# A change to a kernel

A Trainium2 kernel in Tile for eight cores. Each change is traced through the code before it is run; then its result is given, and at the end why.

## The inputs

From the reference program:

~~~python
kernel_name = 'mk_flamingo_gated_d1_seqx_r4_0173ec'
~~~

The reference program's inputs, by name, type and shape, before any split over the cores:

~~~text
x: bfloat16 [4, 512, 256]
ctx_1024: bfloat16 [4, 512, 256]
g_xattn: bfloat16 [1]
g_ffn: bfloat16 [1]
L0_xattn_Wq: bfloat16 [256, 256]
L0_xattn_bq: bfloat16 [256]
L0_xattn_Wk: bfloat16 [256, 256]
L0_xattn_bk: bfloat16 [256]
L0_xattn_Wv: bfloat16 [256, 256]
L0_xattn_bv: bfloat16 [256]
L0_xattn_Wo: bfloat16 [256, 256]
L0_xattn_bo: bfloat16 [256]
L0_ffn_w_router: bfloat16 [256, 8]
L0_ffn_fc1_w: bfloat16 [8, 256, 512]
L0_ffn_fc2_w: bfloat16 [8, 256, 256]
L0_ffn_gate_w: bfloat16 [256, 512]
L0_ffn_up_w: bfloat16 [256, 512]
L0_ffn_down_w: bfloat16 [512, 256]
~~~

## The kernel

This version passes the check below.

~~~python
from contextlib import ExitStack
from concourse import mybir
from concourse.masks import make_identity
import concourse.bass as bass
AF = mybir.ActivationFunctionType
ALU = mybir.AluOpType
AX = mybir.AxisListType
ET = mybir.EngineType
BF = mybir.dt.bfloat16
F32 = mybir.dt.float32
F32R = mybir.dt.float32r
SAFE = 280.0
def input_shard_spec():
    return {
        "x": (("core_a", "core_b"), "hbm", None),
        "ctx_1024": (("core_a", "core_b"), None, None),
    }
def kernel(tc, ins, outs):
    nc = tc.nc
    out = outs[0]
    with (
        tc.sbuf_pool(name="const", bufs=1) as cst,
        tc.sbuf_pool(name="work", bufs=2) as wk,
        tc.sbuf_pool(name="pp", bufs=8) as ppool,
        tc.psum_pool(name="ps_m", bufs=2) as ps_m,
        tc.psum_pool(name="ps_o", bufs=1) as ps_o,
        tc.psum_pool(name="ps_y", bufs=1) as ps_y,
        ExitStack() as late,
    ):
        early = ExitStack()
        ps_s = early.enter_context(tc.psum_pool(name="ps_s", bufs=2))
        x_sb = cst.tile([128, 2, 256], BF, name="x_sb")
        c_sb = cst.tile([128, 4, 256], BF, name="c_sb")
        w_sb = {n: cst.tile([128, 2, 256], BF, name=n) for n in ("Wk", "Wq", "Wv", "Wo")}
        def wload(eng, n):
            eng.dma_start(out=w_sb[n][:], in_=ins["L0_xattn_" + n][:, :].rearrange("(t p) d -> p t d", p=128))
        def wload_half(eng, n, t):
            eng.dma_start(out=w_sb[n][:, t, :], in_=ins["L0_xattn_" + n][t * 128:(t + 1) * 128, :])
        xv = ins["x"][0].rearrange("(t p) d -> t p d", p=128)
        cv = ins["ctx_1024"][0].rearrange("(t p) d -> p t d", p=128)
        rows = cst.tile([1, 4, 256], BF, name="rows")
        def row_load(i, n):
            nc.sync.dma_start(out=rows[:, i, :], in_=ins["L0_xattn_" + n][None, :])
        nc.sync.dma_start(out=x_sb[:, 0, :], in_=xv[0])
        wload_half(nc.scalar, "Wk", 0)
        nc.sync.dma_start(out=c_sb[:, 0:2, :], in_=cv[:, 0:2])
        wload_half(nc.scalar, "Wq", 0)
        nc.scalar.preload_act_table(AF.Exp)
        nc.sync.dma_start(out=c_sb[:, 2:4, :], in_=cv[:, 2:4])
        row_load(0, "bq")
        wload_half(nc.sync, "Wk", 1)
        wload_half(nc.sync, "Wq", 1)
        wload(nc.sync, "Wv")
        nc.sync.dma_start(out=x_sb[:, 1, :], in_=xv[1])
        row_load(1, "bv")
        row_load(2, "bo")
        grow = cst.tile([1, 2], BF, name="grow")
        nc.sync.dma_start(out=grow[:, 0:1], in_=ins["g_xattn"][None, :])
        nc.sync.dma_start(out=grow[:, 1:2], in_=ins["g_ffn"][None, :])
        wload(nc.sync, "Wo")
        wr = cst.tile([128, 2, 8], BF, name="wr")
        nc.sync.dma_start(out=wr[:], in_=ins["L0_ffn_w_router"][:, :].rearrange("(t p) e -> p t e", p=128))
        gate = cst.tile([128, 2, 512], BF, name="gate")
        up = cst.tile([128, 2, 512], BF, name="up")
        down = cst.tile([128, 4, 256], BF, name="down")
        fc1 = cst.tile([128, 8, 2, 512], BF, name="fc1")
        fc2 = cst.tile([128, 8, 2, 256], BF, name="fc2")
        nc.sync.dma_start(out=gate[:], in_=ins["L0_ffn_gate_w"][:, :].rearrange("(t p) e -> p t e", p=128))
        nc.sync.dma_start(out=up[:], in_=ins["L0_ffn_up_w"][:, :].rearrange("(t p) e -> p t e", p=128))
        nc.sync.dma_start(out=down[:], in_=ins["L0_ffn_down_w"][:, :].rearrange("(t p) e -> p t e", p=128))
        for e in range(0, 8, 2):
            nc.sync.dma_start(out=fc1[:, e:e + 2], in_=ins["L0_ffn_fc1_w"][e:e + 2].rearrange("e (t p) f -> p e t f", p=128))
            nc.sync.dma_start(out=fc2[:, e:e + 2], in_=ins["L0_ffn_fc2_w"][e:e + 2].rearrange("e (t p) f -> p e t f", p=128))
        warm = cst.tile([128, 512], BF, name="warm")
        nc.vector.memset(warm[:], 0.0)
        ident = cst.tile([128, 128], BF, name="ident")
        make_identity(nc, ident[:])
        mhalf = cst.tile([128, 1], F32, name="mhalf")
        nc.vector.memset(mhalf[:], -0.5)
        ones = cst.tile([1, 128], BF, name="ones")
        nc.vector.memset(ones[:], 1.0)
        c256 = cst.tile([128, 128], BF, name="c256")
        nc.vector.memset(c256[:], 1.0 / 256.0)
        vaug = cst.tile([128, 4, 16, 17], BF, name="vaug")
        nc.vector.memset(vaug[:, :, :, 16:17], 1.0)
        vaug2 = cst.tile([128, 4, 2, 2, 8, 17], BF, name="vaug2")
        pw = ps_s.tile([128, 512], F32, name="s")
        for _ in range(5):
            nc.tensor.matmul(pw[:], lhsT=warm[:, 0:128], rhs=warm[:], start=True, stop=True)
        identf = cst.tile([128, 128], F32, name="identf")
        def ln_stats(src, tag):
            st = wk.tile([128, 6], F32, name="st" + tag)
            nc.vector.bn_stats(out=st[:], in_=src)
            return ln_rest(st, tag)
        def ln_rest(st, tag):
            mv = wk.tile([128, 2], F32, name="mv" + tag)
            nc.vector.bn_aggr(out=mv[:], in_=st[:])
            rs = wk.tile([128, 1], F32, name="rs" + tag)
            ve = wk.tile([128, 1], F32, name="ve" + tag)
            nc.vector.tensor_scalar(out=ve[:], in0=mv[:, 1:2], scalar1=1e-5, scalar2=None, op0=ALU.add)
            nc.gpsimd.tensor_tensor(out=rs[:], in0=ve[:], in1=mhalf[:], op=ALU.pow)
            return mv, rs
        def ln_apply(dst, src, mv, rs):
            nc.vector.tensor_scalar(out=dst, in0=src, scalar1=mv[:, 0:1], scalar2=rs[:], op0=ALU.subtract, op1=ALU.mult)
        def transpose_w(pool, tag, dst, src):
            pt = pool.tile([128, 2, 256], BF, name=tag)
            for ib in range(2):
                for ob in range(2):
                    nc.tensor.transpose(pt[:, ib, ob * 128:(ob + 1) * 128], src[:, ob, ib * 128:(ib + 1) * 128], ident[:])
            nc.vector.tensor_copy(out=dst[:], in_=pt[:])
        def transpose_half(pool, tag, dst, src, ob):
            pt = pool.tile([128, 2, 128], BF, name=tag)
            for ib in range(2):
                nc.tensor.transpose(pt[:, ib, :], src[:, ob, ib * 128:(ib + 1) * 128], ident[:])
            nc.vector.tensor_copy(out=dst[:, :, ob * 128:(ob + 1) * 128], in_=pt[:])
        xln = cst.tile([128, 2, 256], BF, name="xln")
        wkT, wqT, wvT = [cst.tile([128, 2, 256], BF, name=n) for n in ("wkT", "wqT", "wvT")]
        woT = cst.tile([128, 2, 256], F32R, name="woT")
        woTb = cst.tile([128, 2, 256], BF, name="woTb")
        ctxT = cst.tile([128, 2, 512], BF, name="ctxT")
        kT = cst.tile([128, 2, 512], BF, name="kT")
        qn = cst.tile([128, 2, 2, 128], BF, name="qn")
        qz = cst.tile([128, 2, 2, 8, 128], BF, name="qz")
        bqc = cst.tile([128, 2], F32, name="bqc")
        cn = cst.tile([128, 2, 2, 8, 16], F32, name="cn")
        def ctx_transpose(hf, pool, tag, copy):
            pt = pool.tile([128, 2, 256], BF, name=tag)
            for ib in range(2):
                for t in range(2):
                    nc.tensor.transpose(pt[:, ib, t * 128:(t + 1) * 128], c_sb[:, 2 * hf + t, ib * 128:(ib + 1) * 128], ident[:])
            copy(out=ctxT[:, :, hf * 256:(hf + 1) * 256], in_=pt[:])
        def xtrans(t, pool, tag, copy=nc.vector.tensor_copy):
            xT = wk.tile([128, 2, 128], BF, name="xT")
            pt = pool.tile([128, 2, 128], BF, name=tag)
            for ib in range(2):
                nc.tensor.transpose(pt[:, ib, :], xln[:, t, ib * 128:(ib + 1) * 128], ident[:])
            copy(out=xT[:], in_=pt[:])
            return xT
        def kproj(b, pool, tag):
            pk = pool.tile([128, 512], F32, name=tag)
            for hf in range(2):
                for ib in range(2):
                    ks = slice(hf * 256, (hf + 1) * 256)
                    nc.tensor.matmul(pk[:, ks], lhsT=wkT[:, ib, b * 128:(b + 1) * 128], rhs=ctxT[:, ib, ks], start=ib == 0, stop=ib == 1)
            return pk
        def qproj(t, b, xT, first=False):
            pq = ps_m.tile([128, 128], F32, name="m")
            for ib in range(2):
                nc.tensor.matmul(pq[:], lhsT=wqT[:, ib, b * 128:(b + 1) * 128], rhs=xT[:, ib, :], start=ib == 0, stop=ib == 1)
            if first:
                nc.vector.scalar_tensor_tensor(
                    out=qz[:, b, t, 0:2, :], in0=pq[:].unsqueeze(1).to_broadcast([128, 2, 128]), scalar=bqc[:, b:b + 1],
                    in1=hfull[:, 0:2, :], op0=ALU.add, op1=ALU.mult)
            nc.vector.tensor_scalar(out=qn[:, b, t, :], in0=pq[:], scalar1=bqc[:, b:b + 1], scalar2=None, op0=ALU.add)
        def qmask(t, b, h, n, eng=nc.vector):
            eng.tensor_tensor(
                out=qz[:, b, t, h:h + n, :], in0=qn[:, b, t:t + 1, :].to_broadcast([128, n, 128]),
                in1=hfull[:, h:h + n, :], op=ALU.mult)
        def vproj(kb):
            pv = ps_m.tile([128, 256], F32, name="m")
            for ib in range(2):
                nc.tensor.matmul(pv[:], lhsT=ctxT[:, ib, kb * 128:(kb + 1) * 128], rhs=wvT[:, ib, :], start=ib == 0, stop=ib == 1)
            nc.vector.tensor_copy(out=vaug[:, kb, :, 0:16], in_=pv[:].rearrange("p (h s) -> p h s", s=16))
        class Att:
            def __init__(self, t):
                self.t = t
                self.p = {}
            def scores(self, i):
                b, h = i // 4, (2 * i) % 8
                s = ps_s.tile([128, 4, 256], F32, name="s")
                for kb in range(4):
                    nc.tensor.matmul(
                        s[:, kb, :], lhsT=kT[:, b, kb * 128:(kb + 1) * 128],
                        rhs=qz[:, b, self.t, h:h + 2, :].rearrange("p h q -> p (h q)"), start=True, stop=True)
                p = ppool.tile([128, 4, 2, 128], BF, name="p")
                nc.scalar.activation(out=p[:].rearrange("p k h q -> p (k h q)"), in_=s[:].rearrange("p k q -> p (k q)"), func=AF.Exp, scale=0.25)
                self.p[i] = p
            def pv(self, i):
                if i == 0:
                    self.po = (ps_y if self.t else ps_o).tile([128, 16, 17], F32, name="y" if self.t else "po")
                p = self.p.pop(i)
                for hh in range(2):
                    h = 2 * i + hh
                    for kb in range(4):
                        nc.tensor.matmul(self.po[:, h, :], lhsT=p[:, kb, hh, :], rhs=vaug[:, kb, h, :], start=kb == 0, stop=kb == 3)
            def normalise(self):
                rc = wk.tile([128, 16], F32, name="rc")
                nc.vector.reciprocal(out=rc[:], in_=self.po[:, :, 16])
                nc.vector.tensor_tensor(
                    out=cn[:, :, self.t], in0=self.po[:, :, 0:16].rearrange("p (b h) s -> p b h s", b=2),
                    in1=rc[:].rearrange("p (b h) -> p b h", b=2).unsqueeze(3).to_broadcast([128, 2, 8, 16]), op=ALU.mult)
        def safe_attention():
            cnv = cn[:].rearrange("p b t h s -> p b (t h) s")
            qzv = qz[:].rearrange("p b t h q -> p b (t h) q")
            vv = vaug2[:].rearrange("p k b t h s -> p k b (t h) s")
            for t in range(2):
                nc.vector.tensor_copy(out=vaug2[:, :, :, t], in_=vaug[:].rearrange("p k (b h) s -> p k b h s", b=2))
            for b in range(2):
                with tc.For_i(0, 16) as i:
                    vh = wk.tile([128, 4, 17], BF, name="vh")
                    nc.vector.tensor_copy(out=vh[:], in_=vv[:, :, b, bass.ds(i, 1), :].rearrange("p k a s -> p k (a s)"))
                    s = ps_m.tile([128, 512], F32, name="m")
                    nc.tensor.matmul(s[:], lhsT=qzv[:, b, bass.ds(i, 1), :].rearrange("p a q -> p (a q)"), rhs=kT[:, b, :], start=True, stop=True)
                    nm = wk.tile([128, 1], F32, name="nm")
                    nc.vector.reduce_max(out=nm[:], in_=s[:], axis=AX.X)
                    nc.vector.tensor_scalar(out=nm[:], in0=nm[:], scalar1=-0.25, scalar2=None, op0=ALU.mult)
                    p = wk.tile([128, 512], BF, name="psafe")
                    nc.scalar.activation(out=p[:], in_=s[:], func=AF.Exp, scale=0.25, bias=nm[:])
                    ptp = ps_m.tile([128, 4, 128], BF, name="m")
                    for kb in range(4):
                        nc.tensor.transpose(ptp[:, kb, :], p[:, kb * 128:(kb + 1) * 128], ident[:])
                    pT = wk.tile([128, 4, 128], BF, name="psafeT")
                    nc.vector.tensor_copy(out=pT[:], in_=ptp[:])
                    po = ps_o.tile([128, 17], F32, name="po")
                    for kb in range(4):
                        nc.tensor.matmul(po[:], lhsT=pT[:, kb, :], rhs=vh[:, kb, :], start=kb == 0, stop=kb == 3)
                    rc = wk.tile([128, 1], F32, name="rcs")
                    nc.vector.reciprocal(out=rc[:], in_=po[:, 16:17])
                    nc.vector.tensor_scalar(out=cnv[:, b, bass.ds(i, 1), :].rearrange("p a s -> p (a s)"), in0=po[:, 0:16], scalar1=rc[:], scalar2=None, op0=ALU.mult)
        tg = cst.tile([128, 2], F32, name="tg")
        borow = cst.tile([1, 256], BF, name="borow")
        wrc = cst.tile([128, 2, 8], F32, name="wrc")
        class Post:
            def __init__(self, t):
                self.t = t
                self.x1 = wk.tile([128, 256], F32, name="x1")
                self.x2T = wk.tile([128, 2, 128], BF, name="x2T")
                self.x2s = wk.tile([128, 8, 2, 128], BF, name="x2s")
                self.se = wk.tile([128, 8], BF, name="se")
            def run(self, copy):
                t, x1, x2T = self.t, self.x1, self.x2T
                ptt = (ps_o if t else ps_m).tile([128, 2, 128], F32, name="po" if t else "m")
                for ib in range(2):
                    nc.tensor.transpose(ptt[:, ib, :], cn[:, ib, t].rearrange("p h s -> p (h s)"), identf[:])
                cT = wk.tile([128, 2, 128], F32R, name="cT")
                nc.vector.tensor_copy(out=cT[:], in_=ptt[:])
                px = ps_m.tile([128, 256], F32, name="m")
                nc.tensor.matmul(px[:], lhsT=ones[:], rhs=borow[:], start=True, stop=False)
                yield
                for ib in range(2):
                    nc.tensor.matmul(px[:], lhsT=cT[:, ib, :], rhs=woT[:, ib, :], start=False, stop=ib == 1)
                nc.vector.scalar_tensor_tensor(out=x1[:], in0=px[:], scalar=tg[:, 0:1], in1=x_sb[:, t, :], op0=ALU.mult, op1=ALU.add)
                mv, rs = ln_stats(x1[:], "b")
                yield
                p1 = ps_m.tile([128, 2, 128], F32, name="m")
                for ib in range(2):
                    nc.tensor.transpose(p1[:, ib, :], x1[:, ib * 128:(ib + 1) * 128], identf[:])
                x1T = wk.tile([128, 2, 128], F32, name="x1T")
                copy(out=x1T[:], in_=p1[:])
                x2 = wk.tile([128, 256], BF, name="x2")
                ln_apply(x2[:], x1[:], mv, rs)
                yield
                pl = ps_m.tile([128, 8], F32, name="m")
                for ib in range(2):
                    nc.tensor.matmul(pl[:], lhsT=x1T[:, ib, :], rhs=wrc[:, ib, :], start=ib == 0, stop=ib == 1)
                p2 = ps_m.tile([128, 2, 128], BF, name="m")
                for ib in range(2):
                    nc.tensor.transpose(p2[:, ib, :], x2[:, ib * 128:(ib + 1) * 128], ident[:])
                nc.vector.tensor_copy(out=x2T[:], in_=p2[:])
                mx = wk.tile([128, 8], F32, name="mx")
                nc.vector.max(out=mx[:], in_=pl[:])
                df = wk.tile([128, 1], F32, name="df")
                nc.vector.tensor_scalar(out=df[:], in0=mx[:, 0:1], scalar1=mx[:, 1:2], scalar2=rs[:], op0=ALU.subtract, op1=ALU.mult)
                th = wk.tile([128, 1], F32, name="th")
                nc.scalar.activation(out=th[:], in_=df[:], func=AF.Tanh, scale=0.5)
                m1 = wk.tile([128, 8], F32, name="m1")
                nc.vector.tensor_scalar(out=m1[:], in0=pl[:], scalar1=mx[:, 0:1], scalar2=None, op0=ALU.is_ge)
                c2 = wk.tile([128, 8], F32, name="c2")
                nc.vector.tensor_scalar(out=c2[:], in0=pl[:], scalar1=mx[:, 1:2], scalar2=0.5, op0=ALU.is_ge, op1=ALU.mult)
                dd = wk.tile([128, 8], F32, name="dd")
                nc.vector.tensor_tensor(out=dd[:], in0=m1[:], in1=c2[:], op=ALU.subtract)
                nc.vector.scalar_tensor_tensor(out=self.se[:], in0=dd[:], scalar=th[:], in1=c2[:], op0=ALU.mult, op1=ALU.add)
            def spread(self, hf, copy, pool=(1, 3)):
                x2T, se = self.x2T, self.se
                sb = wk.tile([128, 4, 128], BF, name="sb")
                pe = ps_o.tile([128, 4, 128], F32, name="po")
                for q in range(4):
                    e = 4 * hf + q
                    nc.tensor.matmul(pe[:, q, :], lhsT=se[:, e:e + 1].to_broadcast([128, 128]), rhs=ident[:], start=True, stop=True)
                copy(out=sb[:], in_=pe[:])
                for q in range(4):
                    e = 4 * hf + q
                    eng = nc.gpsimd if q in pool else nc.vector
                    eng.tensor_tensor(out=self.x2s[:, e], in0=x2T[:], in1=sb[:, q:q + 1, :].to_broadcast([128, 2, 128]), op=ALU.mult)
        class Ffn:
            def __init__(self, post):
                self.post = post
                self.h = {}
            def unit(self, u):
                self.up(u, ps_f.tile([128, 512], F32, name="f")[:])
                self.silu(u)
            def up(self, u, ph):
                po = self.post
                for m in range(4):
                    for ib in range(2):
                        if u < 2:
                            w = (gate if m < 2 else up)[:, ib, u * 256 + (m % 2) * 128:u * 256 + (m % 2 + 1) * 128]
                            r = po.x2T[:, ib, :]
                        else:
                            w = fc1[:, u - 2, ib, m * 128:(m + 1) * 128]
                            r = po.x2T[:, ib, :] if m < 2 else po.x2s[:, u - 2, ib, :]
                        nc.tensor.matmul(ph[:, m * 128:(m + 1) * 128], lhsT=w, rhs=r, start=ib == 0, stop=ib == 1)
                self.h[u] = ph
            def silu(self, u):
                ph = self.h[u]
                sl = wk.tile([128, 256], BF, name="sl", bufs=6)
                nc.scalar.activation(out=sl[:], in_=ph[:, 0:256], func=AF.Silu)
                self.h[u] = (ph, sl)
            def mul(self, u):
                ph, sl = self.h[u]
                h = wk.tile([128, 2, 128], BF, name="h", bufs=12)
                nc.vector.tensor_tensor(out=h[:].rearrange("p a b -> p (a b)"), in0=ph[:, 256:512], in1=sl[:], op=ALU.mult)
                self.h[u] = h
            def fc2(self, u, c=None):
                if u == 0:
                    w = 256 if c is None else 128
                    self.y = getattr(self, "y", {})
                    self.y[c] = (ps_o if c else ps_y).tile([128, w], F32, name="po" if c else "y")
                h = self.h[u]
                for kb in range(2):
                    w = down[:, 2 * u + kb, :] if u < 2 else fc2[:, u - 2, kb, :]
                    if c is not None:
                        w = w[:, c * 128:(c + 1) * 128]
                    nc.tensor.matmul(self.y[c][:], lhsT=h[:, kb, :], rhs=w, start=u == 0 and kb == 0, stop=u == 9 and kb == 1)
            def finish(self, c=None):
                t = self.post.t
                cs = slice(0, 256) if c is None else slice(c * 128, (c + 1) * 128)
                nc.vector.scalar_tensor_tensor(
                    out=mine[t if c is None else t + c][:], in0=self.y[c][:], scalar=tg[:, 1:2], in1=self.post.x1[:, cs], op0=ALU.mult, op1=ALU.add)
        order = ExitStack()
        order.enter_context(tc.manual_schedule(engines={ET.PE, ET.Activation, ET.DVE, ET.Pool}))
        hmask = cst.tile([128, 8], F32, name="hmask")
        nc.vector.tensor_reduce(out=hmask[:], in_=ident[:].rearrange("p (h s) -> p h s", s=16), axis=AX.X, op=ALU.add)
        hfull = cst.tile([128, 8, 128], BF, name="hfull")
        nc.gpsimd.tensor_copy(out=hfull[:], in_=hmask[:].unsqueeze(2).to_broadcast([128, 8, 128]))
        mvA, rsA = ln_stats(x_sb[:, 0, :], "a")
        nc.gpsimd.tensor_copy(out=identf[:], in_=ident[:])
        transpose_half(ps_m, "m", wkT, w_sb["Wk"], 0)
        ln_apply(xln[:, 0, :], x_sb[:, 0, :], mvA, rsA)
        nc.tensor.matmul(pw[:, 0:256], lhsT=warm[:, 0:128], rhs=warm[:, 0:256], start=True, stop=True)
        ctx_transpose(0, ps_y, "y", nc.scalar.copy)
        transpose_half(ps_m, "m", wqT, w_sb["Wq"], 0)
        ctx_transpose(1, ps_o, "po", nc.vector.tensor_copy)
        xT = xtrans(0, ps_m, "m", nc.scalar.copy)
        pbq = ps_y.tile([128, 2], F32, name="y")
        for ib in range(2):
            nc.tensor.matmul(pbq[:, ib:ib + 1], lhsT=rows[:, 0, ib * 128:(ib + 1) * 128], rhs=ones[:, 0:1], start=True, stop=True)
        nc.vector.tensor_copy(out=bqc[:], in_=pbq[:])
        stB = wk.tile([128, 6], F32, name="stB")
        pk0 = kproj(0, ps_s, "s")
        for hf in range(2):
            nc.scalar.copy(out=kT[:, 0, hf * 256:(hf + 1) * 256], in_=pk0[:, hf * 256:(hf + 1) * 256])
        qproj(0, 0, xT, first=True)
        transpose_half(ps_y, "y", wkT, w_sb["Wk"], 1)
        qmask(0, 0, 2, 2)
        transpose_half(ps_m, "m", wqT, w_sb["Wq"], 1)
        qmask(0, 0, 4, 4)
        nc.vector.bn_stats(out=stB[:], in_=x_sb[:, 1, :])
        mvB, rsB = ln_rest(stB, "a")
        A, B = Att(0), Att(1)
        A.scores(0)
        A.scores(1)
        qproj(0, 1, xT)
        transpose_w(ps_m, "m", wvT, w_sb["Wv"])
        pk1 = kproj(1, ps_y, "y")
        nc.vector.tensor_copy(out=kT[:, 1, :], in_=pk1[:])
        qmask(0, 1, 0, 4)
        A.scores(2)
        vproj(0)
        ln_apply(xln[:, 1, :], x_sb[:, 1, :], mvB, rsB)
        A.scores(3)
        vproj(1)
        A.scores(4)
        vproj(2)
        qmask(0, 1, 4, 4)
        A.scores(5)
        xT = xtrans(1, ps_m, "m")
        vproj(3)
        qm = cst.tile([128, 2], F32, name="qm")
        km = cst.tile([128, 2, 2], F32, name="km")
        A.scores(6)
        A.pv(0)
        qproj(1, 0, xT)
        qmask(1, 0, 0, 4)
        qproj(1, 1, xT)
        qmask(1, 0, 4, 4, nc.gpsimd)
        qmask(1, 1, 0, 4, nc.gpsimd)
        qmask(1, 1, 4, 4, nc.gpsimd)
        A.scores(7)
        A.pv(1)
        A.pv(2)
        B.scores(0)
        A.pv(3)
        A.pv(4)
        B.scores(1)
        A.pv(5)
        A.pv(6)
        A.pv(7)
        pb = ps_m.tile([128, 4], F32, name="m")
        for ib in range(2):
            nc.tensor.matmul(pb[:, ib:ib + 1], lhsT=rows[:, 1, ib * 128:(ib + 1) * 128], rhs=ones[:, 0:1], start=True, stop=True)
        nc.tensor.matmul(pb[:, 2:4], lhsT=ones[:], rhs=grow[:], start=True, stop=True)
        bvc = cst.tile([128, 2], BF, name="bvc")
        gc = cst.tile([128, 2], F32, name="gc")
        nc.vector.tensor_copy(out=bvc[:], in_=pb[:, 0:2])
        nc.vector.tensor_copy(out=gc[:], in_=pb[:, 2:4])
        nc.scalar.activation(out=tg[:], in_=gc[:], func=AF.Tanh)
        transpose_w(ps_m, "m", woTb, w_sb["Wo"])
        nc.gpsimd.tensor_copy(out=woT[:], in_=woTb[:])
        B.scores(2)
        A.normalise()
        pbo = ps_m.tile([1, 256], F32, name="m")
        for ib in range(2):
            nc.tensor.matmul(pbo[:], lhsT=bvc[:, ib:ib + 1], rhs=woTb[:, ib, :], start=ib == 0, stop=ib == 1)
        nc.vector.tensor_tensor(out=borow[:], in0=pbo[:], in1=rows[:, 2, :], op=ALU.add)
        pwr = ps_m.tile([128, 8], F32, name="m")
        for ib in range(2):
            nc.tensor.matmul(pwr[:], lhsT=c256[:], rhs=wr[:, ib, :], start=ib == 0, stop=ib == 1)
        for ib in range(2):
            nc.vector.tensor_tensor(out=wrc[:, ib, :], in0=wr[:, ib, :], in1=pwr[:], op=ALU.subtract)
        post = [Post(0), Post(1)]
        ga = post[0].run(nc.vector.tensor_copy)
        B.scores(3)
        B.pv(0)
        next(ga)
        B.scores(4)
        next(ga)
        B.pv(1)
        B.pv(2)
        B.scores(5)
        next(ga)
        B.pv(3)
        B.scores(6)
        next(ga, None)
        B.pv(4)
        fa, fb = Ffn(post[0]), Ffn(post[1])
        B.scores(7)
        fa.up(0, ps_m.tile([128, 512], F32, name="m")[:])
        post[0].spread(0, nc.vector.tensor_copy)
        B.pv(5)
        fa.up(1, ps_m.tile([128, 512], F32, name="m")[:])
        B.pv(6)
        B.pv(7)
        B.normalise()
        post[0].spread(1, nc.vector.tensor_copy, (1, 2, 3))
        early_h = [ps_s.tile([128, 2, 512], F32, name="s") for _ in range(2)]
        gb = post[1].run(nc.scalar.copy)
        fa.silu(0)
        fa.silu(1)
        fa.mul(0)
        for u in range(2, 4):
            fa.up(u, early_h[0][:, u - 2, :])
        next(gb)
        fa.mul(1)
        fa.silu(2)
        fa.silu(3)
        fa.up(4, early_h[1][:, 0, :])
        next(gb)
        fa.mul(2)
        fa.mul(3)
        fa.up(5, early_h[1][:, 1, :])
        fa.silu(4)
        fa.silu(5)
        fa.fc2(0)
        fa.fc2(1)
        early.close()
        ps_f = late.enter_context(tc.psum_pool(name="ps_f", bufs=4, reuse_waits="tile"))
        bm = cst.tile([1, 16], F32, name="bm")
        bms = cst.tile([1, 8, 16], F32, name="bms")
        bx = cst.tile([1, 1], F32, name="bx")
        fl = cst.tile([1, 1], mybir.dt.int32, name="fl")
        qk = cst.tile([128, 2], F32, name="qk")
        def extremes(n):
            if n < 4:
                b, hf = n // 2, n % 2
                o, v = km[:, hf, b:b + 1], kT[:, b, hf * 256:(hf + 1) * 256]
            else:
                o, v = qm[:, n - 4:n - 3], qn[:, n - 4].rearrange("p t q -> p (t q)")
            nc.vector.tensor_reduce(out=o, in_=v, axis=AX.X, op=ALU.max, apply_absolute_value=True)
        def bound2():
            nc.vector.tensor_tensor(out=qk[:], in0=km[:, 0], in1=km[:, 1], op=ALU.max)
            nc.vector.tensor_tensor(out=qk[:], in0=qk[:], in1=qm[:], op=ALU.mult)
            pf = ps_m.tile([1, 2, 8], F32, name="m")
            for b in range(2):
                nc.tensor.matmul(pf[:, b, :], lhsT=qk[:, b:b + 1], rhs=hmask[:], start=True, stop=True)
            nc.vector.tensor_copy(out=bm[:], in_=pf[:].rearrange("p b h -> p (b h)"))
        def flagged():
            nc.vector.tensor_reduce(out=bx[:], in_=bms[:].rearrange("p r h -> p (r h)"), axis=AX.X, op=ALU.max)
            nc.vector.tensor_scalar(out=fl[:], in0=bx[:], scalar1=SAFE, scalar2=None, op0=ALU.is_ge)
        mine = [cst.tile([128, w], BF, name="mine%d" % i) for i, w in enumerate((256, 128, 128))]
        every = [cst.tile([128, 8, 256], BF, name="every%d" % i) for i in range(2)]
        part = [every[0][:], every[1][:, :, 0:128], every[1][:, :, 128:256]]
        ov = out.rearrange("b (h t p) d -> t p (b h) d", p=128, h=2)
        def send(cc, i):
            inc = cc.remote_dma_broadcast_einops(part[i], mine[i][:], remote_sem=cc.sems[i], repeat="R p f -> S p R f")
            cc.wait_inc(cc.sems[i], inc, acquire=[part[i]])
            if i != 1:
                nc.sync.dma_start(out=ov[min(i, 1)], in_=every[min(i, 1)][:])
        seq = [(fa, u) for u in range(10)] + [(fb, u) for u in range(10)]
        with tc.collective(replica_groups=[list(range(8))], shared_outs=[bms[:]] + [e[:] for e in every], sems=4) as cc:
            def share():
                inc = cc.remote_dma_broadcast_einops(bms[:], bm[:], remote_sem=cc.sems[3], repeat="R p f -> S p R f")
                cc.wait_inc(cc.sems[3], inc, acquire=[bms[:]])
            stages = {7: lambda: next(gb, None), 17: bound2, 18: share,
                      **{11 + n: (lambda n=n: extremes(n)) for n in range(6)},
                      8: lambda: post[1].spread(0, nc.scalar.copy), 9: lambda: post[1].spread(1, nc.scalar.copy)}
            def down_proj(i, c=0):
                f, u = seq[i]
                if f is fa:
                    f.fc2(u)
                else:
                    f.fc2(u, c)
            down_proj(2)
            for i in range(6, len(seq)):
                f, u = seq[i]
                f.unit(u)
                if i == 6:
                    next(gb)
                    fa.mul(4)
                f, u = seq[i - 1]
                f.mul(u)
                stages.get(i, lambda: None)()
                down_proj(i - 3)
                if i == 12:
                    fa.finish()
                    send(cc, 0)
            down_proj(17)
            fb.mul(9)
            for v in range(1):
                fb.fc2(v, 1)
            down_proj(18)
            for v in range(1, 6):
                fb.fc2(v, 1)
            down_proj(19)
            fb.finish(0)
            send(cc, 1)
            for v in range(6, 10):
                fb.fc2(v, 1)
            fb.finish(1)
            send(cc, 2)
            flagged()
        order.close()
        flag = nc.values_load(fl[0:1, 0:1], min_val=0, max_val=1)
        with tc.If(flag, preferred_fallthrough_block=False):
            safe_attention()
            for t in range(2):
                po = Post(t)
                for _ in po.run(nc.vector.tensor_copy):
                    pass
                for hf in range(2):
                    po.spread(hf, nc.vector.tensor_copy)
                f = Ffn(po)
                for u in range(10):
                    f.unit(u)
                    f.mul(u)
                    for c in (0, 1) if t else (None,):
                        f.fc2(u, c)
                for c in (0, 1) if t else (None,):
                    f.finish(c)
            with tc.collective(replica_groups=[list(range(8))], shared_outs=[e[:] for e in every], sems=3) as cc:
                for i in range(3):
                    send(cc, i)
~~~

## The check

Each version is built for the chip and then run in the instruction-level simulator with its race detector on. The run must end, and the outputs must be finite and agree with the reference within bounds. A version can fail by a data race, a semaphore race, a deadlock, NaN or inf, wrong values, a read of memory that it has not written, or a refusal by the build. The simulator fills memory that was never written with NaN and refuses most reads of bytes that still belong to an earlier tile. Tile gives a tile its slot at its first write; tiles of one tag take their slots in the order in which the code first writes them, while other ready work may be reordered; a deadlock over slots is found when the kernel is built.

## Change 1, to the kernel above

~~~diff
--- before.py
+++ after.py
@@ -234,12 +234,13 @@
                     nc.tensor.transpose(ptt[:, ib, :], cn[:, ib, t].rearrange("p h s -> p (h s)"), identf[:])
                 cT = wk.tile([128, 2, 128], F32R, name="cT")
                 nc.vector.tensor_copy(out=cT[:], in_=ptt[:])
+                yield
                 px = ps_m.tile([128, 256], F32, name="m")
                 nc.tensor.matmul(px[:], lhsT=ones[:], rhs=borow[:], start=True, stop=False)
-                yield
                 for ib in range(2):
                     nc.tensor.matmul(px[:], lhsT=cT[:, ib, :], rhs=woT[:, ib, :], start=False, stop=ib == 1)
                 nc.vector.scalar_tensor_tensor(out=x1[:], in0=px[:], scalar=tg[:, 0:1], in1=x_sb[:, t, :], op0=ALU.mult, op1=ALU.add)
+                yield
                 mv, rs = ln_stats(x1[:], "b")
                 yield
                 p1 = ps_m.tile([128, 2, 128], F32, name="m")
@@ -247,6 +248,7 @@
                     nc.tensor.transpose(p1[:, ib, :], x1[:, ib * 128:(ib + 1) * 128], identf[:])
                 x1T = wk.tile([128, 2, 128], F32, name="x1T")
                 copy(out=x1T[:], in_=p1[:])
+                yield
                 x2 = wk.tile([128, 256], BF, name="x2")
                 ln_apply(x2[:], x1[:], mv, rs)
                 yield
@@ -257,6 +259,7 @@
                 for ib in range(2):
                     nc.tensor.transpose(p2[:, ib, :], x2[:, ib * 128:(ib + 1) * 128], ident[:])
                 nc.vector.tensor_copy(out=x2T[:], in_=p2[:])
+                yield
                 mx = wk.tile([128, 8], F32, name="mx")
                 nc.vector.max(out=mx[:], in_=pl[:])
                 df = wk.tile([128, 1], F32, name="df")
@@ -420,18 +423,21 @@
             nc.vector.tensor_tensor(out=wrc[:, ib, :], in0=wr[:, ib, :], in1=pwr[:], op=ALU.subtract)
         post = [Post(0), Post(1)]
         ga = post[0].run(nc.vector.tensor_copy)
+        def adv(g, n=1):
+            for _ in range(n):
+                next(g, None)
         B.scores(3)
         B.pv(0)
-        next(ga)
+        adv(ga)
         B.scores(4)
-        next(ga)
+        adv(ga, 2)
         B.pv(1)
         B.pv(2)
         B.scores(5)
-        next(ga)
+        adv(ga, 2)
         B.pv(3)
         B.scores(6)
-        next(ga, None)
+        adv(ga, 2)
         B.pv(4)
         fa, fb = Ffn(post[0]), Ffn(post[1])
         B.scores(7)
@@ -442,27 +448,31 @@
         B.pv(6)
         B.pv(7)
         B.normalise()
-        post[0].spread(1, nc.vector.tensor_copy, (1, 2, 3))
+        fa.silu(0)
+        fa.silu(1)
+        post[0].spread(1, nc.scalar.copy, (0, 1, 2, 3))
         early_h = [ps_s.tile([128, 2, 512], F32, name="s") for _ in range(2)]
         gb = post[1].run(nc.scalar.copy)
-        fa.silu(0)
-        fa.silu(1)
+        fa.up(2, early_h[0][:, 0, :])
+        fa.silu(2)
         fa.mul(0)
-        for u in range(2, 4):
-            fa.up(u, early_h[0][:, u - 2, :])
-        next(gb)
+        adv(gb)
+        fa.up(3, early_h[0][:, 1, :])
+        fa.silu(3)
         fa.mul(1)
-        fa.silu(2)
-        fa.silu(3)
+        fa.mul(2)
+        adv(gb)
         fa.up(4, early_h[1][:, 0, :])
-        next(gb)
-        fa.mul(2)
+        fa.silu(4)
+        adv(gb)
+        fa.fc2(0)
+        adv(gb)
         fa.mul(3)
         fa.up(5, early_h[1][:, 1, :])
-        fa.silu(4)
         fa.silu(5)
-        fa.fc2(0)
         fa.fc2(1)
+        adv(gb)
+        fa.mul(4)
         early.close()
         ps_f = late.enter_context(tc.psum_pool(name="ps_f", bufs=4, reuse_waits="tile"))
         bm = cst.tile([1, 16], F32, name="bm")
@@ -480,6 +490,7 @@
         def bound2():
             nc.vector.tensor_tensor(out=qk[:], in0=km[:, 0], in1=km[:, 1], op=ALU.max)
             nc.vector.tensor_tensor(out=qk[:], in0=qk[:], in1=qm[:], op=ALU.mult)
+        def bound3():
             pf = ps_m.tile([1, 2, 8], F32, name="m")
             for b in range(2):
                 nc.tensor.matmul(pf[:, b, :], lhsT=qk[:, b:b + 1], rhs=hmask[:], start=True, stop=True)
@@ -501,25 +512,24 @@
             def share():
                 inc = cc.remote_dma_broadcast_einops(bms[:], bm[:], remote_sem=cc.sems[3], repeat="R p f -> S p R f")
                 cc.wait_inc(cc.sems[3], inc, acquire=[bms[:]])
-            stages = {7: lambda: next(gb, None), 17: bound2, 18: share,
-                      **{11 + n: (lambda n=n: extremes(n)) for n in range(6)},
-                      8: lambda: post[1].spread(0, nc.scalar.copy), 9: lambda: post[1].spread(1, nc.scalar.copy)}
+            stages = {6: lambda: adv(gb), 7: lambda: adv(gb),
+                      8: lambda: post[1].spread(0, nc.scalar.copy), 9: lambda: post[1].spread(1, nc.scalar.copy),
+                      **{10 + n: (lambda n=n: extremes(n)) for n in range(6)},
+                      16: bound2, 18: bound3, 19: share}
             def down_proj(i, c=0):
                 f, u = seq[i]
                 if f is fa:
                     f.fc2(u)
                 else:
                     f.fc2(u, c)
-            down_proj(2)
             for i in range(6, len(seq)):
                 f, u = seq[i]
                 f.unit(u)
                 if i == 6:
-                    next(gb)
-                    fa.mul(4)
+                    down_proj(2)
+                stages.get(i, lambda: None)()
                 f, u = seq[i - 1]
                 f.mul(u)
-                stages.get(i, lambda: None)()
                 down_proj(i - 3)
                 if i == 12:
                     fa.finish()
~~~

### Trace

1. The hunks, in order.
   - `Post.run`: the yields move. The body now has six yields and so seven segments: (1) `ptt`, `cT`; (2) `px`, `x1`; (3) `ln_stats`; (4) `p1`, `x1T`; (5) `x2`; (6) `pl`, `p2`, `x2T`; (7) `mx` to `se`. Tags "m", "po".
   - `adv` is added; `ga` is driven by 1, 2, 2, 2.
   - After `B.normalise()`: silus 0 and 1 move ahead of `spread(1, nc.scalar.copy, (0, 1, 2, 3))`; `up`, `silu`, `mul`, `fc2` are interleaved with five `adv(gb)`; `mul(4)` moves before `early.close()`.
   - `bound2` is split into `bound2` and `bound3` (`pf`, `bm`).
   - `stages` is renumbered; the stage call moves ahead of `f.mul(u)`; `down_proj(2)` moves after unit 6.

2. Are the generators exhausted? `next(g, None)` on seven segments needs seven calls. For `ga`: 1+2+2+2 = 7, so `se` of post 0 is written before `spread(0)`. For `gb`: after `mul(0)`, after `mul(2)`, after `silu(4)`, after `fc2(0)`, after `fc2(1)`, then stages 6 and 7: seven. `post[1].spread` runs at stages 8 and 9, and `fb` starts at i=10, so `x2T`, `se` and `x2s` of post 1 have their writers first. The safe path's `for _ in po.run(...)` runs every segment.

3. Is every unit's chain whole? Calls for `fa`: up 0 to 5, each once. Silu order 0, 1, 2, 3, 4, 5; mul order 0, 1, 2, 3, 4 before the loop, and i=6 does `f.mul(u)` with `seq[5]`. `mul(4)` is thus called once, and each mul finds the tuple `(ph, sl)`. fc2: 0 and 1 before the loop, 2 at i=6 by `down_proj(2)`, 3 by `down_proj(i - 3)`, 4 at i=7 and so on. Each comes after its mul: 4 was multiplied before the loop, 5 at i=6 and consumed at i=8. The accumulation still begins at u=0 and ends at u=9.

4. Tag "m", two slots, with PE, ACT, DVE and Pool held in code order. Around `ga`: `ptt`, `px`, `p1`, `pl`, `p2`, then `up(0)`, `up(1)`. `up(0)` and `up(1)` take the slots of `p2` and `pl`; the last reader of `pl` is `c2`. Segments 6 and 7 come in one `adv(ga, 2)`, so `c2` is emitted before `up(0)`. Around `gb`: `up(0)`, `up(1)`, `px`, `p1`, `pl`, `p2`, `pf`. `px` needs `mul(0)`, `p1` needs `mul(1)`, `pl` needs the `x1` read of `px`, `p2` needs the `x1T` copy. All are emitted earlier.

5. Can `pl`, held across a yield, block something? In `gb`, segment 6 is at i=6 and its readers `mx`, `m1`, `c2` at i=7. Between them come `mul(5)`, `down_proj(3)` and `unit(7)`, on tags "h", "y", "f" and "sl". The next "m" tile is `pf` at i=18. No writer waits for a later reader.

6. Tag "po", one slot. Order before the safe path: the `pt` of `ctx_transpose(1)`, A's `po`, `pe` of spread(0), `pe` of spread(1), `ptt` of `gb`, `pe` at 8 and 9, then `fb.y[1]`. Each reader precedes the next writer. The spread(1) reader is now on ACT: its order is exp of B7, silu 0, silu 1, copy of `pe`, silu 2. Silus 0 and 1 need only `up(0)` and `up(1)`, which precede the `pe` matmuls on PE. `ptt` on PE follows `up(2)`; the copy waits on neither. No cycle.

7. Cross-engine order in the interleaved block. PE: up 2, ptt, up 3, px, up 4, fc2 0, p1, up 5, fc2 1. DVE: mul 0, cT, mul 1, mul 2, x1 and statistics, mul 3, x2, mul 4. ACT: silu 2, silu 3, silu 4, x1T, silu 5. `px` needs `cT`, which needs `ptt`; x1 needs px; p1 needs x1, and x1T needs p1. Mul 2 needs silu 2, and mul 3 needs silu 3. Pool runs the four x2s products and then `rs`; the products need `sb` and `x2T` only, and x2 on DVE waits for `rs`. Each arrow points backwards in the code.

8. Are the new operands legal? The four spread products on Pool read `x2T` and `sb` and write `x2s`, all SBUF, so the Trainium skill's PSUM page bar on GpSimd touching PSUM is not met; the `pe` copy is on ScalarE, which that page allows to read PSUM. `sb` is bf16 in SBUF.

9. `early_h` and `ps_f`. Is a bank handed over while `mul(5)` still reads it? "s" tiles come as pw, pk0, eight A, eight B, then `early_h[0]` and `[1]`, the 19th and 20th; alternating slots give `[0]` the first. Four "f" tiles of one bank lie over four banks: units 6 and 7 over `[0]`, 8 and 9 over `[1]`. `[0]` is last read by `mul(3)`, long before unit 6. `[1]` is last read by `mul(5)` at i=6, before unit 8 in the code. With `reuse_waits="tile"` the wait is on the old tile's accessors. If unit 6 lay over `[1]`, the PE would sit before segment 6's `pl` and `p2`, DVE's `x2T` would stall, and `mul(5)` behind it: a cycle. The starting version has the same shape: `next(gb)` there puts PE work between unit 6 and `mul(5)`, and DVE work ahead of it. The slot count closes it.

10. The "f" ring later: unit i needs `mul(i-4)`, emitted in trip i-3. At i=10: unit 10 needs `mul(6)` from i=7. At i=19: unit 19 needs `mul(15)` from i=16. The stage call before `mul(i-1)` adds PE work only after unit i, whose waits are already satisfied by earlier DVE work. Tag "sl" has 6 slots: silu 6 needs mul 0. Closed.

11. The flag path. `extremes(0..5)` run at i=10 to 15, writing all of `km` and `qm`; `bound2` at 16 reads them, `bound3` at 18 reads `qk` and writes `bm`, `share` at 19 sends it, and `flagged()` reads `bms` after the wait. `cc.sems[3]` keeps one send call and one wait in the code. The remote order stays send 0, share, send 1, send 2 on every core, and each send still names its own semaphore, so no increment moves to another semaphore. `finish` at i=12 still follows `down_proj(9)`.

12. Same values? `se`, `x1`, `x2` and the weights come from the same operations; only the engine of some products and copies changed. `rs` and `mv` of "b" live across yields, but each keeps its bytes until its last access, and with two slots and no third allocation until the safe path no writer waits for them.

13. Forecast: nothing found stands. The riskiest access is `mul(5)` reading `early_h[1]` after `early.close()` with unit 6 already issued; the slot order, with `[0]` under units 6 and 7 and `mul(3)` emitted earlier, closes it. The version should pass, with a residual chance of a slot cycle there.

Verdict before the run: it passes the check (chance of passing: 88 in 100).

### Result

The version deadlocked.

~~~text
concourse.bass_interp.DeadlockException: Deadlock detected!
Core 0, ins I-777, BassTilePoolBoundary (release boundary of pool ps_s) from kernel.py::476 deadlocked waiting for instruction I-815, InstTensorTensor from kernel.py::315 to complete in instruction I-777
Core 0, ins I-777, BassTilePoolBoundary (release boundary of pool ps_s) from kernel.py::476 deadlocked waiting for instruction I-1829, BassTileRelease from test.py::544 to start in instruction I-777
Core 0, ins I-778, BassTilePoolBoundary (alloc boundary of pool ps_f) from kernel.py::477 deadlocked waiting for instruction I-777, BassTilePoolBoundary (release boundary of pool ps_s) from kernel.py::476 to start in instruction I-778
Core 0, ins I-795, InstMatmult from kernel.py::305 deadlocked waiting for instruction I-778, BassTilePoolBoundary (alloc boundary of pool ps_f) from kernel.py::477 to complete in instruction I-795
Core 0, ins I-796, InstMatmult from kernel.py::305 deadlocked waiting for instruction I-778, BassTilePoolBoundary (alloc boundary of pool ps_f) from kernel.py::477 to complete in instruction I-796
Core 0, ins I-796, InstMatmult from kernel.py::305 deadlocked waiting for instruction I-795, InstMatmult from kernel.py::305 to start in instruction I-796
Core 0, ins I-797, InstMatmult from kernel.py::305 deadlocked waiting for instruction I-796, InstMatmult from kernel.py::305 to start in instruction I-797
Core 0, ins I-798, InstMatmult from kernel.py::305 deadlocked waiting for instruction I-778, BassTilePoo
~~~

## Trying a fix

I-777, the release boundary of ps_s at line 476, waits for I-815, a TensorTensor of `mul` at line 315: `mul(5)`, the only read of `early_h` emitted after `early.close()`. I-778, the ps_f boundary, waits for I-777, and I-795, a matmul of unit 6, waits for I-778. Five `adv(gb)` leave segment 6 to stage 6. Its `p2` transposes queue on PE behind unit 6; its `x2T` copy waits for them on DVE, ahead of `mul(5)`. Step 9 drew this chain, but the boundary joins both `early_h` tiles, so slot order does not open it. In the starting version the DVE work there, `x2`, needs no later PE result. The moved stage call set it off. Putting `mul(5)` ahead of stage 6 opens the ring; putting it before the close keeps the new stage order. The message is cut.

~~~diff
--- before.py
+++ after.py
@@ -474,4 +474,5 @@
         adv(gb)
         fa.mul(4)
+        fa.mul(5)
         early.close()
         ps_f = late.enter_context(tc.psum_pool(name="ps_f", bufs=4, reuse_waits="tile"))
@@ -530,5 +531,6 @@
                 stages.get(i, lambda: None)()
                 f, u = seq[i - 1]
-                f.mul(u)
+                if i > 6:
+                    f.mul(u)
                 down_proj(i - 3)
                 if i == 12:
~~~

`mul(5)` now needs only `up(5)` and `silu(5)`, both emitted before the boundary, so ps_s can be released before unit 6. The guard keeps each `mul` to one call, and `down_proj(5)` at trip 8 still follows its product. Tag "h" has twelve slots and keeps its order. The remaining risk is a fault that the deadlock hid, in the renumbered stages or the collective; their producers and slot readers all precede their users, so that weighs little. Chance of passing: 90 in 100.

The patched version passed the check.

The run confirms that the ring is gone and that no second fault lay behind it; the patched version was not run on a chip. The patch cures the fault and gives up only `mul(5)` standing after unit 6 is issued. "needs only `up(5)` and `silu(5)`" names the data alone: on in-order DVE `mul(5)` also follows `x2`, which waits for `rs` on Pool. Restoring `f.mul(u)` ahead of the stage call would likely serve too, untested.

## Why change 1 failed

The message gives the rule: while the build orders the instructions, a new pool opened on the space of a closed one waits as a whole for the release of the old one, and so for every reader of the old pool's tiles. `manual_schedule` fixes the order on PE and DVE, so each instruction ahead of the last such reader must be free of PE work behind the new pool's first write. Before the change, `x2` met this: it needs `x1`, `mv` and `rs`.

On a chip. The build stops while the instructions are being ordered, so no program exists and nothing reaches a chip.

The trace in hindsight. Step 9 reached the very ring, "If unit 6 lay over `[1]` ... a cycle", and then dismissed it with "The slot count closes it". It assumed that `reuse_waits="tile"` makes unit 6 wait only for the tile whose bank it takes, and that units 6 and 7 lie over `[0]`. Neither was established; the message shows the matmuls waiting for the boundary of the whole pool.

Its second support was false as well: "The starting version has the same shape". There the `p1` copy is `nc.scalar.copy` on ACT, and the segment gives DVE only `ln_apply(x2[:], x1[:], mv, rs)`; the `mul(4)` that follows needs no later PE result either. Comparing what each version's DVE work at i=6 reads, `x1` against `p2`, would have shown the difference.

Step 10's claim that the stage call "adds PE work only after unit i, whose waits are already satisfied by earlier DVE work" left out the DVE copy ahead of `mul(5)`, and it is false at i=6, where unit 6 waits for `mul(5)`, which is later DVE work. Step 13 repeated step 9's error when it let the slot order close that access. Step 7 ended before the loop, where the ring lies.

To carry over. When a change puts work before the last reader of a closed PSUM pool, and a new pool is opened on its space, trace the in-order engines from the new pool's first write to that reader, without relying on which slot lies over which.
